# A change to a kernel

A Trainium2 kernel in raw Bass. Each change is traced through the code before it is run; then its result is given, and at the end why.

## The inputs

From the reference program:

~~~python
kernel_name = 'mk_prb_d2_jaxref_r8_a6f717'
~~~

The reference program's inputs, by name, type and shape:

~~~text
L0_attn_hidden_states: float32 [4, 512, 256]
L0_attn_Wq: float32 [256, 256]
L0_attn_Wk: float32 [256, 256]
L0_attn_Wv: float32 [256, 256]
L0_attn_Wo: float32 [256, 256]
L0_attn_gate: float32 [1, 16, 1, 1]
L0_ffn_gate_w: float32 [8, 256]
L0_ffn_gate_proj: float32 [8, 176, 256]
L0_ffn_up_proj: float32 [8, 176, 256]
L0_ffn_down_proj: float32 [8, 256, 176]
L1_attn_log_decay: float32 [16]
L1_attn_Wq: float32 [256, 256]
L1_attn_Wk: float32 [256, 256]
L1_attn_Wv: float32 [256, 256]
L1_attn_Wo: float32 [256, 256]
L1_attn_Wg1: float32 [256, 16]
L1_attn_Wg2: float32 [16, 256]
L1_attn_norm_w: float32 [256]
L1_ffn_w_router: float32 [256, 8]
L1_ffn_w_gate: float32 [8, 256, 512]
L1_ffn_w_up: float32 [8, 256, 512]
L1_ffn_w_down: float32 [8, 512, 256]
~~~

## The kernel

This version passes the check below. Parts that the changes do not touch are left out, as marked.

~~~python
from contextlib import ExitStack
import concourse.bass as bass
from concourse import mybir
F32 = mybir.dt.float32
F32R = mybir.dt.float32r
BF16 = mybir.dt.bfloat16
U32 = mybir.dt.uint32
I32 = mybir.dt.int32
ALU = mybir.AluOpType
ACT = mybir.ActivationFunctionType
AX_X = mybir.AxisListType.X
P = 128
BATCHES = 4
SEQ = 512
TOK = BATCHES * SEQ
TILES = SEQ // P
D = 256
KT = D // P
HEADS = 16
HD = D // HEADS
HG = 4
GROUPS = HEADS // HG
# ... lines 23 to 35 left out
CH = 128
VW = 32
# ... lines 38 to 47 left out
        mm = nc.tensor.matmul(out, al, bh, start=False, stop=last and i == n - 1, skip_group_check=True)
# ... lines 49 to 57 left out
class Norm:
    def __init__(self, nc, sb, sem, slots=1):
# ... lines 60 to 78 left out
    def moments(self, dve, b, xacc):
# ... lines 80 to 88 left out
        nc.vector.tensor_scalar(self.vare[:, at:at + TILES], self.mv[:, at:at + TILES, 1], EPS, None,
                                ALU.add).then_inc(self.vare_done, 1)
    def apply(self, dve, b, xacc, xn):
        nc, at = self.nc, self.at(b)
        dve.wait_ge(self.rstd_done, b + 1)
        for t in range(TILES):
            nc.vector.tensor_scalar(xn[:, t, :], self.rows(xacc, b, t), self.mv[:, at + t, 0:1], self.rstd[:, at + t:at + t + 1],
                                    ALU.subtract, ALU.mult).then_inc(self.xn_done, 1)
class Routing:
    def __init__(self, nc, sb, sem, slots=1):
# ... lines 99 to 110 left out
    def load(self, sp, io):
        sp.dma_start(self.iota8[:, :, :], io["iota8"].rearrange("p (t e) -> p t e", e=E)).then_inc(self.iota_in, 16)
# ... lines 113 to 133 left out
    def weigh_pair(self, dve, b, wts):
        nc, at = self.nc, self.at(b)
        dve.wait_ge(self.exp_done, b + 1)
        nc.vector.tensor_scalar(self.w1[:, at], self.gap[:, at], 1.0, None, ALU.add).then_inc(self.weighed, 1)
# ... lines 138 to 141 left out
        nc.vector.tensor_tensor(wts[1][:, bass.ds(b * TILES, TILES)], self.w2[:, at], self.gap[:, at],
                                ALU.mult).then_inc(self.weighed, 1)
class Dispatch:
    def __init__(self, nc, sb, sem, hot, ps, inrow, inblk=None, ids=None, posi=None, early=None):
# ... lines 146 to 149 left out
        self.causal, self.after, self.before = tmp("causal", [P, P]), tmp("after", [P, P]), sb("before", [P, 1])
# ... lines 151 to 167 left out
    def load(self, sp, io):
        for dst, src in ((self.causal, "causal"), (self.after, "after"), (self.before, "before")):
            sp.dma_start(dst[:, :], io[src]).then_inc(self.tables_in, 16)
# ... lines 171 to 173 left out
    def prepare(self, dve):
# ... lines 175 to 178 left out
        nc.vector.tensor_scalar(self.p1[:, :], self.before[:, :], -1.0, float(P), ALU.mult, ALU.add).then_inc(routed, 1)
        nc.vector.tensor_scalar(self.iota[:, :], self.after[:, 0:BLOCKS + 1], 1.0, None, ALU.subtract).then_inc(routed, 1)
        dve.wait_ge(routed, 3)
        nc.vector.tensor_scalar(self.pad[:, :], self.iota[:, :], float(P), self.p1[:, 0:1], ALU.mult, ALU.add).then_inc(routed, 1)
        nc.vector.tensor_scalar(self.over[:, :], self.after[:, 0:TOK // P], float(P), float(P), ALU.mult,
                                ALU.subtract).then_inc(routed, 1)
    def pick(self, dve):
        self.nc.vector.tensor_tensor(self.picks[:, :, :], self.hot[0][:, :, :], self.hot[1][:, :, :], ALU.add).then_inc(self.cast, 1)
# ... lines 187 to 197 left out
    def positions(self, dve):
# ... lines 199 to 205 left out
        nc.vector.tensor_reduce(self.nblk[:, :], self.above[:, :, :], AX_X, ALU.add).then_inc(routed, 1)
        dve.wait_ge(routed, 8)
        dve.wait_ge(self.ones_set, 2)
        nc.vector.tensor_tensor_scan(self.ends[:, :], self.ones8[:, :], self.nblk[:, :], 0.0, ALU.mult, ALU.add).then_inc(routed, 1)
# ... lines 210 to 212 left out
        nc.vector.tensor_scalar(self.base[:, :], self.base[:, :], float(P), 1.0, ALU.mult, ALU.subtract).then_inc(routed, 1)
        dve.wait_ge(routed, 11)
        nc.vector.tensor_tensor(self.place[:, :, :], self.ps[:, 0:T * E].rearrange("p (t e) -> p t e", e=E),
                                self.base[:, :].unsqueeze(1).to_broadcast((P, T, E)), ALU.add).then_inc(routed, 1)
        dve.wait_ge(routed, 12)
        for i in range(2):
            nc.vector.tensor_tensor(self.chosen[:, i * T:(i + 1) * T, :], self.hot[i][:, :, :], self.place[:, :, :],
                                    ALU.mult).then_inc(routed, 1)
        dve.wait_ge(routed, 14)
        nc.vector.tensor_reduce(self.pos[:, :], self.chosen[:, :, :], AX_X, ALU.add).then_inc(routed, 1)
# ... lines 223 to 228 left out
        nc.vector.tensor_scalar(self.blk1[:, :], self.blki[:, :], 1.0, None, ALU.add).then_inc(routed, 1)
        nc.vector.tensor_scalar(self.row1[:, :], self.rowi[:, :], 1.0, None, ALU.add).then_inc(routed, 1)
    def spread_ids(self, dve):
# ... lines 232 to 236 left out
        nc.vector.tensor_scalar(self.ids[:, :, 0:B], self.inblk[:, :, :], self.p1[:, 0:1], None, ALU.mult).then_inc(self.rows_done, 1)
        nc.vector.tensor_tensor(self.ids[:, :, B:2 * B], self.inblk[:, :, :],
                                self.iota[:, 0:PAIRS].unsqueeze(2).to_broadcast((P, PAIRS, B)), ALU.mult).then_inc(self.rows_done, 1)
# ... lines 240 to 246 left out
    def owners(self, dve):
# ... lines 248 to 251 left out
        nc.vector.tensor_reduce(self.whose[:, :], self.passed[:, :, :], AX_X, ALU.add).then_inc(routed, 1)
# ... lines 253 to 262 left out
    def tables(self, dve):
# ... lines 264 to 268 left out
        nc.vector.scalar_tensor_tensor(slot_id[:, :], inv[:, B:2 * B], float(P), inv[:, 0:B], ALU.mult, ALU.add).then_inc(routed, 1)
        dve.wait_ge(routed, 25)
        nc.vector.tensor_scalar(slot_pad[:, :], slot_id[:, :], 0.0, float(2 * TOK), ALU.is_equal, ALU.mult).then_inc(routed, 1)
        nc.vector.scalar_tensor_tensor(inv[:, 0:B], slot_id[:, :], 0.0, self.pad[:, :], ALU.is_equal, ALU.mult).then_inc(routed, 1)
        dve.wait_ge(routed, 27)
        nc.vector.tensor_tensor(slot_id[:, :], slot_id[:, :], inv[:, 0:B], ALU.add).then_inc(routed, 1)
        dve.wait_ge(routed, 28)
        nc.vector.scalar_tensor_tensor(put[:, :], slot_id[:, :], 1.0, slot_pad[:, :], ALU.subtract, ALU.add).then_inc(self.put_done, 1)
# ... lines 277 to 290 left out
def layer0_front(nc, io, scratch, keep):
    with ExitStack() as ctx:
        def sb(name, shape, dt=F32):
            return ctx.enter_context(nc.sbuf_tensor("a_" + name, shape, dt))
        def ps(name, shape):
            return ctx.enter_context(nc.psum_tensor("a_" + name, shape, F32))
        def sem(name):
            return stage_semaphore(nc, keep, "a_" + name)
# ... lines 299 to 301 left out
        ident, cos, sin = sb("ident", [P, P]), sb("cos", [P, SEQ]), sb("sin", [P, SEQ])
# ... lines 303 to 338 left out
        psT, psXH, psV = ps("psT", [P, 2, SEQ]), ps("psXH", [P, 2, SEQ]), ps("psV", [P, TILES, SEQ])
# ... lines 340 to 352 left out
        x_ps, xgT_done, mix_ps, silu_done, mult_done, h_ps, hT_done, y_ps, y_done = (
            sem(n) for n in ("x_ps", "xgT", "mix_ps", "silu", "mult", "h_ps", "hT", "y_ps", "y"))
        RAW, CONSTS, WEIGHTS, SET = 16 * 4, 16 * 3, 16 * 6, 4
# ... lines 356 to 368 left out
        def _(sp):
            def load_x(b):
                sp.dma_start(xacc[:, b * TILES:(b + 1) * TILES, :],
                             io["x"][b].rearrange("(t p) d -> p t d", p=P)).then_inc(x_in[b], 16)
# ... lines 373 to 388 left out
            sp.dma_start(ident[:, :], io["ident"]).then_inc(ident_in, 16)
            load_x(1)
            for dst, src in ((rawqk[:, :, 0:D], "Wq0"), (rawqk[:, :, D:2 * D], "Wk0"),
                             (rawv[:, :, 0:D], "Wv0"), (rawv[:, :, D:D + E], "router0")):
                sp.dma_start(dst, io[src].rearrange("(k p) n -> p k n", p=P)).then_inc(raw_in, 16)
# ... lines 394 to 402 left out
            for k in range(KT):
                for i, name in enumerate(("gate0", "up0")):
                    at = MIX + (2 * k + i) * F0
                    sp.dma_start(w[:, :, at:at + F0], io[name][k * P:(k + 1) * P, :].rearrange("p (e f) -> p e f", f=F0)).then_inc(w_in, 16)
                store_xn(2 + k)
            for k, rows in enumerate((P, F0 - P)):
                at = DOWN + k * D
                sp.dma_start(w[0:rows, :, at:at + D],
                             io["down0"].rearrange("(e f) n -> f e n", f=F0)[k * P:k * P + rows, :, :]).then_inc(w_in, 16)
            for dst, src in ((cos, "cos"), (sin, "sin"), (headmask, "headmask")):
                sp.dma_start(dst[:, :], io[src]).then_inc(consts_in, 16)
# ... lines 414 to 419 left out
        def _(pool):
# ... lines 421 to 464 left out
            nc.gpsimd.memset(v32[:, :, :, HD:HD + 1], 1.0).then_inc(set_done, 1)
            nc.gpsimd.memset(v32[:, :, :, HD + 1:VW], 0.0).then_inc(set_done, 1)
# ... lines 467 to 471 left out
        def _(act):
# ... lines 473 to 543 left out
            for dst, src in ((wv, rawv), (wqk, rawqk)):
                nc.scalar.activation(dst[0][:, :, :], src, ACT.Copy).then_inc(w_hi, 1)
# ... lines 546 to 557 left out
        def _(dve):
# ... lines 559 to 576 left out
            def mix(b, _):
                dve.wait_ge(mix_ps, b + 1)
                dve.wait_ge(silu_done, b + 1)
                nc.vector.tensor_tensor(h[b % 2][:, 0:F0], h[b % 2][:, 0:F0], psM[:, b % 2, F0:2 * F0], ALU.mult).then_inc(mult_done, 1)
# ... lines 581 to 585 left out
            def sine(n, i):
                if n == 0 and i == 0:
                    dve.wait_ge(consts_in, CONSTS)
# ... lines 589 to 593 left out
            def cosine(n, i):
                dve.wait_ge(sined, 2 * n + i + 1)
                nc.vector.tensor_tensor(qk[n][:, half(i), :], qk[n][:, half(i), :],
                                        cos[:, :].unsqueeze(1).to_broadcast((P, KT, SEQ)), ALU.mult).then_inc(cosined, 1)
            def rotate(n, i):
                dve.wait_ge(cosined, 2 * n + i + 1)
                nc.vector.tensor_tensor(qk[n][:, 2 * i, :], qk[n][:, 2 * i, :], crossed[:, 0, :], ALU.subtract)
                nc.vector.tensor_tensor(qk[n][:, 2 * i + 1, :], qk[n][:, 2 * i + 1, :], crossed[:, 1, :], ALU.add).then_inc(rotated, 1)
# ... lines 602 to 609 left out
            def feature(n, i):
                dve.wait_ge(exp_done, 2 * n + i + 1)
                nc.vector.scalar_tensor_tensor(feat[:, half(i), :], qk[n][:, half(i), :], 0.0, feat[:, half(i), :],
                                               ALU.max, ALU.add).then_inc(features, 1)
            def memory(n):
                dve.wait_ge(memory_ps, n + 1)
                for k in range(KT):
                    nc.vector.tensor_tensor(mem[:, n * KT + k, :], psT[:, 0, MW * k:MW * (k + 1)], headmask[:, :],
                                            ALU.mult).then_inc(memory_copied, 1)
# ... lines 619 to 667 left out
        def _(pe):
# ... lines 669 to 711 left out
            def memorise(n):
# ... lines 713 to 715 left out
                for k in range(KT):
                    for t in range(TILES):
                        mm = nc.tensor.matmul(psT[:, 0, MW * k:MW * (k + 1)], kf[n][:, t, k * P:(k + 1) * P],
                                              v32[:, t, HH * k:HH * (k + 1), 0:HD + 1], start=t == 0, stop=t == TILES - 1,
                                              skip_group_check=True)
# ... lines 721 to 786 left out
def middle(nc, io, scratch, keep):
    with ExitStack() as ctx:
        def sb(name, shape, dt=F32):
            return ctx.enter_context(nc.sbuf_tensor("b_" + name, shape, dt))
        def sem(name):
            return stage_semaphore(nc, keep, "b_" + name)
# ... lines 793 to 797 left out
        ident, identb = sb("ident", [P, P]), sb("identb", [P, P], BF16)
# ... lines 799 to 808 left out
        after, before = sb("after", [P, P]), sb("before", [P, 1])
# ... lines 810 to 819 left out
        scale, both = sb("scale", [P, 2, HEADS]), sb("both", [P, 2, D])
# ... lines 821 to 827 left out
        low, lowT, sg = sb("low", [P, TILES, HD]), sb("lowT", [HD, SEQ]), sb("sg", [P, TILES, D])
        qd, kd = sb("qd", [P, KT, SEQ]), sb("kd", [P, TILES, D])
# ... lines 830 to 834 left out
        psV = ctx.enter_context(nc.psum_tensor("b_psV", [P, SEQ], F32))
# ... lines 836 to 840 left out
        stack_in, max_in, max_out = sems("stack_in", GROUPS), sems("max_in", GROUPS), sem("max_out")
# ... lines 842 to 853 left out
        half_ps, half_done, rest_done, qd_done, kd_done = (
            sem(n) for n in ("half_ps", "half", "rest", "qd", "kd"))
# ... lines 856 to 862 left out
        CONSTS, WEIGHTS = 7 * 16, 7 * 16
# ... lines 864 to 884 left out
        def _(sp):
            def load(b, g):
                for op, dst, order in ((0, qst, Q_PARTS), (1, kst, K_PARTS)):
                    for i, part in enumerate(order):
                        row = (g % 2) * HG * HD
                        src = scratch["parts"][b, part, KT * op + g // 2, row:row + HG * HD, :]
                        sp.dma_start(dst[g][i * HD:(i + 1) * HD, :, :],
                                     src.rearrange("(h d) t -> d h t", d=HD)).then_inc(stack_in[g], 16)
                sp.dma_start(vst[g][:, :, :], scratch["v"][b, :, g * HG * VW:(g + 1) * HG * VW]
                             .rearrange("(t p) n -> p t n", p=P)).then_inc(stack_in[g], 16)
            def send_max(n, g, i, before=None):
                sp.wait_ge(nmT_copied, n)
                if before is not None:
                    sp.wait_ge(max_in[(g - 1) % GROUPS], before)
# ... lines 899 to 903 left out
            sp.dma_start(ident[:, :], io["ident"]).then_inc(ident_in, 16)
            load(0, 1)
            for dst, src in ((after[:, :], io["after"]), (rel[:, :], io["rel"]), (causal[:, :], io["causal"]),
# ... lines 907 to 909 left out
                sp.dma_start(dst, src).then_inc(consts_in, 16)
            routing.load(sp, io)
            for dst, src in ((rqk[:, :, 0:D], "Wq1"), (rqk[:, :, D:2 * D], "Wk1"), (rv, "Wv1"),
                             (rr[:, :, 0:E], "router1"), (rr[:, :, E:RW], "Wg1"),
                             (wo[:, :, :], "Wo0")):
                sp.dma_start(dst, io[src].rearrange("(k p) n -> p k n", p=P)).then_inc(weights_in, 16)
            sp.dma_start(wg2[:, :], io["Wg2"]).then_inc(weights_in, 16)
# ... lines 917 to 920 left out
            def attend(b, g, last, beside):
# ... lines 922 to 928 left out
                if not last:
                    sp.wait_ge(probs_used, TILES * (GROUPS * b + g + 1))
                    load(b + 1, g)
                beside(TILES - 1)
            def store_q(n):
                sp.wait_ge(qd_done, n + 1)
                sp.dma_start(scratch["qd"][n].rearrange("k p n -> p k n"), qd[:, :, :]).then_inc(stored, 16)
# ... lines 936 to 942 left out
            def store_gate(n):
                sp.wait_ge(gate_done, n + 1)
                sp.dma_start(scratch["sg"][n].rearrange("(t p) n -> p t n", p=P), sg[:, :, :]).then_inc(stored, 16)
# ... lines 946 to 960 left out
        def _(pool):
# ... lines 962 to 964 left out
            def combine(t):
                def step(n):
# ... lines 967 to 969 left out
                    nc.gpsimd.tensor_tensor(combined[:, t, :], both[:, 0, :], both[:, 1, :], ALU.add).then_inc(combined_done, 1)
                return step
            def decay_q(n):
# ... lines 973 to 975 left out
                nc.gpsimd.tensor_tensor(qd[:, :, :].rearrange("p k (c n) -> p k c n", n=CH),
                                        half[:, :, :].rearrange("p k (c n) -> p k c n", n=CH),
                                        qdec[:, :, :].unsqueeze(2).to_broadcast((P, KT, SEQ // CH, CH)), ALU.mult).then_inc(qd_done, 1)
            def fetch(n):
# ... lines 980 to 983 left out
                nc.gpsimd.tensor_tensor(y0_held[:, :], norm.neghalf[:, 0:1], norm.neghalf[:, 0:1], ALU.add).then_inc(y0_free, 1)
# ... lines 985 to 1007 left out
            pool.wait_ge(ones, GROUPS)
# ... lines 1009 to 1012 left out
            nc.gpsimd.memset(v32[:, :, :, HD:VW], 0.0).then_inc(padded, 1)
            for i, (dst, src) in enumerate(((wqk, rqk), (wv, rv), (wr, rr))):
                pool.wait_ge(w_hi, i + 1)
                nc.gpsimd.tensor_tensor(dst[1][:, :, :], src[:, :, :], dst[0][:, :, :].bitcast(F32), ALU.subtract).then_inc(w_lo, 1)
            pool.wait_ge(consts_in, CONSTS)
            pool.wait_ge(tables, TABLES)
            nc.gpsimd.tensor_tensor(decay[:, :, :], decay[:, :, :], causal[:, :].unsqueeze(1).to_broadcast((P, HEADS, CH)),
                                    ALU.mult).then_inc(masked, 1)
            loop(pool, attend, {0: (combine(0),), 1: (combine(1),), 2: (combine(2),), 3: (combine(3),), 6: (power,), 8: (fetch_next,), 10: (decay_q,), 11: (rest(0),), 12: (third,), 13: (rest(1),)})
        @block.scalar
        def _(act):
            def attend(b, g, last, beside):
                for k in range(TILES):
# ... lines 1026 to 1030 left out
                    for h in range(HG):
                        act.wait_ge(scores_ready, HG * (TILES * G + k) + h + 1)
                        nc.scalar.activation(probs[k % PSLOTS][:, h, :], psE[h % 2][:, :], ACT.Exp,
                                             scale=float(HD) ** -0.5).then_inc(scores_used[h % 2], 1)
# ... lines 1035 to 1065 left out
            act.wait_ge(consts_in, CONSTS)
# ... lines 1067 to 1070 left out
            nc.scalar.activation(cdec[:, :], ldrows[:, :], ACT.Exp, scale=float(CH)).then_inc(tables, 1)
# ... lines 1072 to 1075 left out
            for dst, src in ((wqk, rqk), (wv, rv), (wr, rr)):
                nc.scalar.activation(dst[0][:, :, :], src[:, :, :], ACT.Copy).then_inc(w_hi, 1)
# ... lines 1078 to 1080 left out
        def _(dve):
            def reduce(n, i, t):
                for h in range(HG):
                    dve.wait_ge(rows_ready, 16 * n + HG * t + h + 1)
# ... lines 1085 to 1095 left out
            def attend(b, g, last, beside):
                G = GROUPS * b + g
                ahead = not (last and g >= GROUPS - 2)
                for t in range(TILES):
                    if ahead:
                        reduce(G + 2, g % 2, t)
                    if t == 0 and not (last and g == GROUPS - 1):
                        dve.wait_ge(max_out, 16 * G)
                        dve.wait_ge(nmT_ready, G + 2)
                        nc.vector.tensor_copy(nmT[(g + 1) % 2][:, :], psN[0:2 * HG, :]).then_inc(nmT_copied, 1)
# ... lines 1106 to 1112 left out
            def weigh_terms(t):
                def step(n):
# ... lines 1115 to 1118 left out
                    nc.vector.reciprocal(scale[:, :, :], sums[:, :, :, HD]).then_inc(recips, 1)
                    dve.wait_ge(recips, T)
                    nc.vector.tensor_tensor(scale[:, :, :], scale[:, :, :], gates[:, :, :], ALU.mult).then_inc(scaled, 1)
                    dve.wait_ge(scaled, T)
                    dve.wait_ge(combined_done, T - 1)
                    nc.vector.tensor_tensor(both[:, :, :].rearrange("p a (h e) -> p a h e", e=HD), sums[:, :, :, 0:HD],
                                            scale[:, :, :].unsqueeze(3).to_broadcast((P, 2, HEADS, HD)), ALU.mult).then_inc(terms, 1)
# ... lines 1126 to 1133 left out
            def fold(t, n):
# ... lines 1135 to 1137 left out
                nc.vector.scalar_tensor_tensor(x, y0[:, t, :], y0_wts[:, 0, t:t + 1], x, ALU.mult, ALU.add).then_inc(y0_half, 1)
                dve.wait_ge(y0_half, 4 * n + t + 1)
                nc.vector.scalar_tensor_tensor(x, y0[:, TILES + t, :], y0_wts[:, 1, t:t + 1], x, ALU.mult, ALU.add).then_inc(y0_added, 1)
# ... lines 1141 to 1148 left out
            def residual(n):
# ... lines 1150 to 1152 left out
                nc.vector.tensor_tensor(x, psX[:, :, :].rearrange("p a (t n) -> p (a t) n", n=D), x, ALU.add).then_inc(residual_done, 1)
# ... lines 1154 to 1162 left out
            def decay_k(n):
                dve.wait_ge(k_ps, n + 1)
                dve.wait_ge(stored, STORES * n)
                nc.vector.tensor_tensor(kd[:, :, :].rearrange("p t (h e) -> p t h e", e=HD),
                                        psX[:, :, :].rearrange("p a (t h e) -> p (a t) h e", t=2, e=HD),
                                        kdec[:, :].unsqueeze(1).unsqueeze(3).to_broadcast((P, TILES, HEADS, HD)), ALU.mult).then_inc(kd_done, 1)
# ... lines 1169 to 1183 left out
            def copy_lowT(n):
                dve.wait_ge(lowT_ps, n + 1)
                nc.vector.tensor_copy(lowT[:, :], second(n)[0:HD, 1, :]).then_inc(lowT_done, 1)
# ... lines 1187 to 1208 left out
            nc.vector.tensor_copy(identb[:, :], ident[:, :]).then_inc(identb_done, 1)
# ... lines 1210 to 1212 left out
            for t in range(TILES):
                reduce(1, 1, t)
                if t == 0:
                    dve.wait_ge(nmT_ready, 1)
                    nc.vector.tensor_copy(nmT[0][:, :], psN[0:2 * HG, :]).then_inc(nmT_copied, 1)
            split_max(1, 1, reused=False)
            dve.wait_ge(g_done, 1)
            nc.vector.tensor_scalar(gates[:, 0, :], gates[:, 1, :], -1.0, 1.0, ALU.mult, ALU.add).then_inc(omg_done, 1)
# ... lines 1221 to 1231 left out
        def _(pe):
# ... lines 1233 to 1279 left out
            def heads(t):
                def step(n):
                    if t == 0:
                        pe.wait_ge(out_copied, GROUPS * (n + 1))
# ... lines 1284 to 1287 left out
                    elif t == 1:
                        for used in rows_used:
                            pe.wait_ge(used, 2 * TILES * GROUPS * BATCHES)
# ... lines 1291 to 1344 left out
            def turn_low(n):
                pe.wait_ge(low_done, n + 1)
                for t in range(TILES):
                    mm = nc.tensor.transpose(second(n)[0:HD, 1, t * P:(t + 1) * P], low[:, t, :], ident[:, :])
                mm.then_inc(lowT_ps, 1)
            def project_gate(n):
# ... lines 1351 to 1354 left out
                for t in range(TILES):
                    mm = nc.tensor.matmul(second(n)[:, t // 2, (t % 2) * D:(t % 2 + 1) * D], lowT[:, t * P:(t + 1) * P],
                                          wg2[:, :], start=True, stop=True, skip_group_check=True)
                mm.then_inc(gate_ps, 1)
            def turn_k(n):
                pe.wait_ge(half_done, 2 * n + 2)
                for t in range(TILES):
                    for k in range(KT):
                        at = t % 2 * D + k * P
                        mm = nc.tensor.transpose(psX[:, t // 2, at:at + P], half[:, k, t * P:(t + 1) * P], ident[:, :])
# ... lines 1365 to 1378 left out
            for t in range(TILES):
                rows(0, 0, t, 0, range(HG))
            pe.wait_ge(identb_done, 1)
            for t in range(TILES):
                rows(1, 1, t, 0, range(HG))
                if t == 0:
                    turn_max(0, 0)
            pe.wait_ge(ones, GROUPS)
            def ready():
                pe.wait_ge(consts_in, CONSTS)
# ... lines 1389 to 1393 left out
NC = SEQ // CH
CHUNKS = BATCHES * NC
UPDATES = NC - 1
CSLOTS = 3
WCOLS = KT * H1 * 2 + HT1 * D
def main_order():
    steps = [("scores", 0, g) for g in range(GROUPS)]
    for n in range(CHUNKS):
        ahead = [("scores", n + 1, g) if n + 1 < CHUNKS else ("rest", n, g) for g in range(GROUPS)]
# ... lines 1403 to 1415 left out
def layer1_main(nc, io, scratch, keep, out):
    with ExitStack() as ctx:
        def sb(name, shape, dt=F32):
            return ctx.enter_context(nc.sbuf_tensor("d_" + name, shape, dt))
        def ps(name, shape):
            return ctx.enter_context(nc.psum_tensor("d_" + name, shape, F32))
        def sem(name):
            return stage_semaphore(nc, keep, "d_" + name)
        def sems(name, n):
            return [sem(f"{name}{i}") for i in range(n)]
        xacc, wts = keep["xacc"], keep["wts"]
        take, put, expert = (keep["routes"][n] for n in ("take", "put", "expert"))
        decay, cdec = keep["decay"], keep["cdec"]
        w = sb("w", [P, E, WCOLS])
        GATE, UP, DOWN = 0, KT * H1, 2 * KT * H1
        xg = [sb(f"xg{i}", [P, D]) for i in range(XSLOTS)]
        xT = [sb(f"xT{i}", [P, KT, P]) for i in range(2)]
        hidden = sb("hidden", [P, 4, H1])
# ... lines 1434 to 1440 stand in the diff
        kd, sg, qd = ([sb(f"{n}{s}", [P, D]) for s in range(CSLOTS)] for n in ("kd", "sg", "qd"))
        probs = [sb(f"probs{g}", [P, HG * CH]) for g in range(GROUPS)]
        headsT = sb("headsT", [P, GROUPS * CH])
        state, update = sb("state", [P, KT, P]), sb("update", [P, KT, P])
        o, sq, ss, rs = sb("o", [P, D]), sb("sq", [P, D]), sb("ss", [P, HEADS]), sb("rs", [P, HEADS])
# ... lines 1446 to 1451 stand in the diff
        x_ps, xT_done, gate_ps, silu_done, up_ps, mult_done, h_ps, hT_done, y_ps, y_done = (
            sem(n) for n in ("x_ps", "xT", "gate_ps", "silu", "up_ps", "mult", "h_ps", "hT", "y_ps", "y"))
        neghalf_set = sem("neghalf")
# ... lines 1455 to 1465 stand in the diff
            for kind, n, s in order:
                if kind in parts:
                    parts[kind](n, s)
        def updates_before(n):
            return UPDATES * (n // NC) + n % NC
        def states_before(n):
            return (UPDATES - 1) * (n // NC) + max(n % NC - 1, 0)
        block = ctx.enter_context(nc.Block())
        @block.sync
        def _(sp):
            def load_weights(e):
                for name, at, k in (("gate1", GATE, KT), ("up1", UP, KT), ("down1", DOWN, HT1)):
                    n = KT * H1
                    sp.dma_start(w[:, e:e + 1, at:at + n].rearrange("p a (k n) -> p (a k) n", k=k),
                                 io[name][e].rearrange("(k p) n -> p k n", p=P)).then_inc(w_in[e], 16)
# ... lines 1481 to 1483 left out
            def load_stacks(n):
                s, b, t = n % CSLOTS, n // NC, slice(n % NC * CH, (n % NC + 1) * CH)
                if n >= CSLOTS:
                    sp.wait_ge(gated[s], n // CSLOTS)
                for op, dst, parts in ((0, qst, Q_PARTS), (1, kst, K_PARTS)):
                    for i, part in enumerate(parts):
                        sp.dma_start(dst[s][i * HD:(i + 1) * HD, :, :],
                                     scratch["parts1"][b, part, KT * op:KT * (op + 1), :, t]
                                     .rearrange("k (h d) t -> d (k h) t", d=HD)).then_inc(chunk_in[s], 16)
            def load_rest(n):
                s, b, t = n % CSLOTS, n // NC, slice(n % NC * CH, (n % NC + 1) * CH)
                sp.dma_start(v[s][:, :, :].rearrange("p h w -> p (h w)"), scratch["v1"][b, t, :]).then_inc(chunk_in[s], 16)
                sp.dma_start(kd[s][:, :], scratch["kd"][b, t, :]).then_inc(chunk_in[s], 16)
                sp.dma_start(sg[s][:, :], scratch["sg"][b, t, :]).then_inc(chunk_in[s], 16)
                sp.dma_start(qd[s][:, :].rearrange("p (k n) -> p k n", k=KT),
                             scratch["qd"][b, :, :, t].rearrange("k p n -> p k n")).then_inc(chunk_in[s], 16)
            def load_chunk(n):
                load_stacks(n)
                load_rest(n)
            sp.dma_start(ident[:, :], io["ident"]).then_inc(ident_in, 16)
            load_weights(0)
            load_stacks(0)
# ... lines 1506 to 1512 stand in the diff
            load_chunk(1)
            weights_loaded(1)
            load_weights(2)
            load_chunk(2)
            load_weights(3)
            weights_loaded(2)
            for e in range(4, E):
                load_weights(e)
                weights_loaded(e - 1)
            weights_loaded(E - 1)
            for n in range(CSLOTS, CHUNKS):
                load_chunk(n)
            for s in range(YSLOTS):
                sp.wait_ge(put_out[s], 16 * ((BLOCKS - 1 - s) // YSLOTS + 1))
# ... lines 1527 to 1560 left out
        def _(act):
# ... lines 1562 to 1576 left out
            def own(n, _):
                act.wait_ge(probs_used, n + 1)
                act.wait_ge(out_ps, n)
                nc.scalar.activation(headsT[:, :], ps0[:, :], ACT.Copy).then_inc(heads_copied, 1)
            def turn_normed(n, _):
                act.wait_ge(normT_ps, n + 1)
                act.wait_ge(o_ps, n)
                nc.scalar.activation(normT[:, :, :], psT.rearrange("p (k n) -> p k n", k=KT), ACT.Copy).then_inc(normT_done, 1)
            walk({"own": own, "turn_normed": turn_normed, "gate": gate, "turn_h": turn_h, "down": down})
        @block.vector
        def _(dve):
# ... lines 1588 to 1590 left out
            def up(b, _):
                dve.wait_ge(up_ps, b + 1)
                dve.wait_ge(silu_done, b + 1)
                nc.vector.tensor_tensor(h[b % 2], h[b % 2], psU[:, :], ALU.mult).then_inc(mult_done, 1)
            def weigh(n, g):
                dve.wait_ge(scores_ps[g], n + 1)
                dve.wait_ge(probs_used, n)
                nc.vector.tensor_tensor(probs[g][:, :], (ps1 if g % 2 else ps0)[:, :],
                                        decay[:, HG * g:HG * g + HG, :].rearrange("p h c -> p (h c)"),
                                        ALU.mult).then_inc(probs_done[g], 1)
            def take_update(n):
                c = n % NC
                if c == NC - 1:
                    return
                dve.wait_ge(consts_in, CONSTS)
                dve.wait_ge(update_ps, updates_before(n) + 1)
                nc.vector.tensor_tensor((update if c else state)[:, :, :], ps1[:, 0:KT * P].rearrange("p (k n) -> p k n", k=KT),
                                        blockmask[:, :].unsqueeze(1).to_broadcast((P, KT, P)), ALU.mult).then_inc(update_done, 1)
# ... lines 1609 to 1615 stand in the diff
                    for k in range(KT):
                        last = nc.vector.scalar_tensor_tensor(state[:, k, :], state[:, k, :], cdec[:, k:k + 1], update[:, k, :],
                                                              ALU.mult, ALU.add)
                    last.then_inc(state_done, 1)
                dve.wait_ge(gated[s], n // CSLOTS + 1)
                nc.vector.tensor_tensor(sq[:, :], o[:, :], o[:, :], ALU.mult).then_inc(squared, 1)
                dve.wait_ge(squared, n + 1)
                nc.vector.tensor_reduce(ss[:, :], sq[:, :].rearrange("p (h d) -> p h d", d=HD), AX_X, ALU.add).then_inc(summed, 1)
                dve.wait_ge(summed, n + 1)
                nc.vector.tensor_scalar(ss[:, :], ss[:, :], 1.0 / HD, EPS, ALU.mult, ALU.add).then_inc(ss_done, 1)
            def normalise(n, _):
                dve.wait_ge(rs_done, n + 1)
                nc.vector.tensor_tensor(o[:, :].rearrange("p (h d) -> p h d", d=HD), o[:, :].rearrange("p (h d) -> p h d", d=HD),
                                        rs[:, :].unsqueeze(2).to_broadcast((P, HEADS, HD)), ALU.mult).then_inc(scaled, 1)
                dve.wait_ge(scaled, n + 1)
                dve.wait_ge(normT_ps, n)
                nc.vector.tensor_tensor(normed[:, :], o[:, :], normw[:, :], ALU.mult).then_inc(normed_done, 1)
            def residual(n, _):
                dve.wait_ge(o_ps, n + 1)
                nc.vector.tensor_tensor(xacc[:, n, :], psO, xacc[:, n, :], ALU.add).then_inc(o_done, 1)
# ... lines 1636 to 1638 left out
            def combine(b, _):
                dve.wait_ge(back_in[b], 32)
                dve.wait_ge(o_done, TILES * (b + 1))
                for i in range(2):
                    if i:
                        dve.wait_ge(half_added, b + 1)
                    for t in range(TILES):
                        n = b * TILES + t
                        last = nc.vector.scalar_tensor_tensor(xacc[:, n, :], w[:, b, (i * TILES + t) * D:(i * TILES + t + 1) * D],
                                                              wts[i][:, n:n + 1], xacc[:, n, :], ALU.mult, ALU.add)
# ... lines 1649 to 1652 left out
        def _(pe):
            owner = {}
            def turn(b, _):
# ... lines 1656 to 1661 left out
                for k in range(KT):
                    mm = nc.tensor.transpose(psX[:, k * P:(k + 1) * P], xg[s][:, k * P:(k + 1) * P], ident[:, :])
# ... lines 1664 to 1683 left out
            def turn_h(b, _):
# ... lines 1685 to 1687 left out
                for k in range(HT1):
                    mm = nc.tensor.transpose(psH[:, k * P:(k + 1) * P], h[b % 2][:, k * P:(k + 1) * P], ident[:, :])
                mm.then_inc(h_ps, 1)
            def down(b, _):
                pe.wait_ge(hT_done, b + 1)
                if b:
                    pe.wait_ge(y_done, b)
                for k in range(HT1):
                    mm = nc.tensor.matmul(psY[:, 0:D], hT[b % 2][:, k, :], weights(b, DOWN + k * D, D),
                                          start=k == 0, stop=k == HT1 - 1)
                mm.then_inc(y_ps, 1)
            def scores(n, g):
                s = n % CSLOTS
                if g == 0:
                    pe.wait_ge(chunk_in[s], CHUNK_IN * (n // CSLOTS + 1))
                    if n:
# ... lines 1704 to 1709 stand in the diff
                    mm = nc.tensor.matmul((ps1 if g % 2 else ps0)[:, i * CH:(i + 1) * CH], kst[s][:, HG * g + i, :],
                                          qst[s][:, HG * g + i, :], start=True, stop=True, skip_group_check=True)
                mm.then_inc(scores_ps[g], 1)
            def own(n, _):
                for g in range(GROUPS):
                    pe.wait_ge(probs_done[g], n + 1)
                for g in range(GROUPS):
                    for i in range(HG):
                        mm = nc.tensor.matmul(ps0[VW * i:VW * (i + 1), g * CH:(g + 1) * CH], v[n % CSLOTS][:, HG * g + i, :],
                                              probs[g][:, i * CH:(i + 1) * CH], start=True, stop=True,
                                              tile_position=(0, VW * i), skip_group_check=True)
                mm.then_inc(probs_used, 1)
            def updates(n):
                if n % NC == NC - 1:
                    return
                pe.wait_ge(probs_done[GROUPS - 1], n + 1)
                for k in range(KT):
                    mm = nc.tensor.matmul(ps1[:, k * P:(k + 1) * P], kd[n % CSLOTS][:, k * P:(k + 1) * P],
                                          v[n % CSLOTS][:, k * HH:(k + 1) * HH, 0:HD], start=True, stop=True, skip_group_check=True)
                mm.then_inc(update_ps, 1)
            def outputs(n, _):
                c = n % NC
                updates(n)
                pe.wait_ge(consts_in, CONSTS)
                pe.wait_ge(heads_copied, n + 1)
                if c == 1:
# ... lines 1736 to 1748 stand in the diff
                pe.wait_ge(normT_done, n)
                for k in range(KT):
                    mm = nc.tensor.transpose(psT[:, k * P:(k + 1) * P], normed[:, k * P:(k + 1) * P], ident[:, :])
                mm.then_inc(normT_ps, 1)
            def project(n, _):
                pe.wait_ge(normT_done, n + 1)
                pe.wait_ge(o_done, n)
                for k in range(KT):
                    mm = nc.tensor.matmul(psO, normT[:, k, :], wo[:, k, :], start=k == 0, stop=k == KT - 1, skip_group_check=True)
                mm.then_inc(o_ps, 1)
            walk({"scores": scores, "own": own, "outputs": outputs, "turn_normed": turn_normed, "project": project,
                  "turn": turn, "gate": gate, "up": up, "turn_h": turn_h, "down": down})
def two_layers(nc, io, out):
    with ExitStack() as ctx:
        def sb(name, shape, dt=F32):
            return ctx.enter_context(nc.sbuf_tensor(name, shape, dt))
        def dram(name, shape, dt=F32):
            return nc.dram_tensor("scratch_" + name, shape, dt, kind="Internal").ap()
        scratch = {
            "xn0": dram("xn0", (BATCHES, SEQ, D)),
            "ys0": dram("ys0", (BLOCKS * P, D)),
            "v": dram("v", (BATCHES, SEQ, HEADS * VW)),
            "qf": dram("qf", (BATCHES, KT, P, SEQ)),
            "parts": dram("parts", (BATCHES, 3, 2 * KT, P, SEQ), BF16),
            "max": dram("max", (2 * HG, SEQ), BF16),
            "v1": dram("v1", (BATCHES, SEQ, HEADS * VW)),
            "kd": dram("kd", (BATCHES, SEQ, D)),
            "qd": dram("qd", (BATCHES, KT, P, SEQ)),
            "parts1": dram("parts1", (BATCHES, 3, 2 * KT, P, SEQ), BF16),
            "sg": dram("sg", (BATCHES, SEQ, D)),
# ... lines 1779 to 1782 left out
        with ExitStack() as inner:
# ... lines 1784 to 1786 left out
            layer0_front(nc, io, scratch, keep)
# ... lines 1788 to 1794 left out
            keep["decay"] = inner.enter_context(nc.sbuf_tensor("decay", [P, HEADS, CH], F32))
            keep["cdec"] = inner.enter_context(nc.sbuf_tensor("cdec", [P, KT], F32))
            middle(nc, io, scratch, keep)
            end_stage(nc, keep)
            layer1_main(nc, io, scratch, keep, out)
def constants():
# ... lines 1801 to 1804 left out
    c['ident'] = np.eye(128, dtype=np.float32)
    c['cos'], c['sin'] = np.cos(f).astype(np.float32), np.sin(f).astype(np.float32)
    c['blockmask'] = (p[:, None] // 16 == p[None, :] // 16).astype(np.float32)
    c['headmask'] = np.repeat((p[:, None] // 16 == np.arange(8)[None, :]).astype(np.float32), 17, axis=1)
    c['iota8'] = np.tile(np.arange(8, dtype=np.float32), (128, 4))
    sel = np.zeros((128, 4, 17), np.float32)
    for g in range(4):
        for j in range(17):
            sel[32 * g + j, g, j] = 1
    c['sel17'] = sel.reshape(128, 68)
    c['sel16'] = np.ascontiguousarray(sel[:, :, :16]).reshape(128, 64)
    c['rel'] = np.maximum(p[None, :] - p[:, None], 0).astype(np.float32)
    c['causal'] = (p[None, :] >= p[:, None]).astype(np.float32)
    c['after'] = np.tile((p + 1).astype(np.float32), (128, 1))
    c['before'] = (127 - p).astype(np.float32)[:, None].copy()
    return c
def layout(g):
# ... lines 1822 to 1833 left out
    arrays["log_decay_rows"] = C(np.repeat(g["L1_attn_log_decay"].reshape(KT, HH), HD, axis=1).T)
# ... lines 1835 to 1839 left out
def kernel(**inputs):
# ... lines 1841 to 1846 left out
    io = {}
    for name, a in arrays.items():
        io[name] = nc.dram_tensor(f"in_{name}_dram", a.shape, mybir.dt.from_np(a.dtype), kind="ExternalInput").ap()
# ... lines 1850 to 1853 left out
~~~

## The check

Each version is built for the chip and then run in the instruction-level simulator with its race detector on. The run must end, and the outputs must be finite and agree with the reference within bounds. A version can fail by a data race, a semaphore race, a deadlock, NaN or inf, wrong values, a read of memory that it has not written, or a refusal by the build. The simulator fills memory that was never written with NaN and refuses most reads of bytes that still belong to an earlier tile.

## Change 1, to the kernel above

~~~diff
--- before.py
+++ after.py
@@ -1434,7 +1434,7 @@
         h = [hidden[:, i, :] for i in range(2)]
         hT = [hidden[:, 2 + i, :].rearrange("p (k n) -> p k n", n=P) for i in range(2)]
         y = [sb(f"y{i}", [P, D]) for i in range(YSLOTS)]
-        ident, sel, blockmask = sb("ident", [P, P]), sb("sel", [P, HG * HD]), sb("blockmask", [P, P])
+        ident, blockmask = sb("ident", [P, P]), sb("blockmask", [P, P])
         normw, neghalf, wo = sb("normw", [P, D]), sb("neghalf", [P, HEADS]), sb("wo", [P, KT, D])
         qst, kst = ([sb(f"{n}{s}", [STACK, HEADS, CH], BF16) for s in range(CSLOTS)] for n in ("qst", "kst"))
         v = [sb(f"v{s}", [P, HEADS, VW]) for s in range(CSLOTS)]
@@ -1446,6 +1446,7 @@
         normed, normT = sb("normed", [P, D]), sb("normT", [P, KT, P])
         psG, psU, psH, psY, psX = (ps(n, [P, SEQ]) for n in ("psG", "psU", "psH", "psY", "psX"))
         ps0, ps1, ps2 = (ps(f"ps{i}", [P, SEQ]) for i in range(3))
+        spread = ps0[:, :].rearrange("p (h w) -> p h w", w=VW)
         psT, psO = ps2[:, 0:KT * P], ps2[:, KT * P:KT * P + D]
         ident_in, consts_in, w_in, w_ready = sem("ident_in"), sem("consts"), sems("w_in", E), sem("w_ready")
         gathered, put_out = sems("gathered", XSLOTS), sems("put_out", YSLOTS)
@@ -1455,11 +1456,12 @@
         chunk_in, gated = sems("chunk_in", CSLOTS), sems("gated", CSLOTS)
         scores_ps, probs_done, probs_used = sems("scores_ps", GROUPS), sems("probs", GROUPS), sem("probs_used")
         heads_copied, update_ps, update_done, state_done = (sem(n) for n in ("heads_copied", "update_ps", "update", "state"))
+        carried = sem("carried")
         out_ps, squared, summed, ss_done, rs_done = (sem(n) for n in ("out_ps", "squared", "summed", "ss", "rs"))
         scaled, normed_done, normT_ps, normT_done, o_ps, o_done = (
             sem(n) for n in ("scaled", "normed", "normT_ps", "normT", "o_ps", "o"))
         back_in, half_added, added, stored = sems("back_in", BATCHES), sem("half_added"), sem("added"), sem("stored")
-        CONSTS = 16 * 4
+        CONSTS = 16 * 3
         CHUNK_IN = 16 * (2 * len(Q_PARTS) + 4)
         order = main_order()
         def walk(parts):
@@ -1506,7 +1508,7 @@
             weights_loaded(0)
             load_rest(0)
             load_weights(1)
-            for dst, src in ((sel[:, :], io["sel16"]), (blockmask[:, :], io["blockmask"]),
+            for dst, src in ((blockmask[:, :], io["blockmask"]),
                              (normw[:, :], io["norm_w"].to_broadcast((P, D))),
                              (wo[:, :, :], io["Wo1"].rearrange("(k p) n -> p k n", p=P))):
                 sp.dma_start(dst, src).then_inc(consts_in, 16)
@@ -1609,7 +1611,14 @@
             def gate_out(n):
                 s, c = n % CSLOTS, n % NC
                 dve.wait_ge(out_ps, n + 1)
-                nc.vector.tensor_tensor(o[:, :], ps0[:, 0:D], sg[s][:, :], ALU.mult).then_inc(gated[s], 1)
+                mixed = o[:, :].rearrange("p (h d) -> p h d", d=HD)
+                if c:
+                    nc.vector.tensor_copy(o[:, :], ps1[:, D:2 * D]).then_inc(carried, 1)
+                    dve.wait_ge(carried, 2 * (n - n // NC) - 1)
+                    nc.vector.tensor_tensor(mixed, spread[:, :, 0:HD], mixed, ALU.add).then_inc(carried, 1)
+                    dve.wait_ge(carried, 2 * (n - n // NC))
+                nc.vector.tensor_tensor(mixed, mixed if c else spread[:, :, 0:HD],
+                                        sg[s][:, :].rearrange("p (h d) -> p h d", d=HD), ALU.mult).then_inc(gated[s], 1)
                 if 0 < c < NC - 1:
                     dve.wait_ge(update_done, updates_before(n) + 1)
                     dve.wait_ge(state_done, states_before(n))
@@ -1704,6 +1713,8 @@
                         pe.wait_ge(gated[(n - 1) % CSLOTS], (n - 1) // CSLOTS + 1)
                 elif g == 1:
                     pe.wait_ge(update_done, updates_before(n))
+                    if n:
+                        pe.wait_ge(gated[(n - 1) % CSLOTS], (n - 1) // CSLOTS + 1)
                 else:
                     pe.wait_ge(probs_done[g - 2], n + 1)
                 for i in range(HG):
@@ -1736,13 +1747,12 @@
                     pe.wait_ge(update_done, updates_before(n))
                 elif c:
                     pe.wait_ge(state_done, states_before(n))
+                for g in range(GROUPS):
+                    mm = nc.tensor.transpose(ps0[:, g * CH:(g + 1) * CH], headsT[:, g * CH:(g + 1) * CH], ident[:, :])
                 if c:
                     for k in range(KT):
-                        nc.tensor.matmul(ps0[:, k * P:(k + 1) * P], qd[n % CSLOTS][:, k * P:(k + 1) * P], state[:, k, :],
-                                         start=k == 0, stop=False, skip_group_check=True)
-                for g in range(GROUPS):
-                    mm = nc.tensor.matmul(ps0[:, g * HG * HD:(g + 1) * HG * HD], headsT[:, g * CH:(g + 1) * CH], sel[:, :],
-                                          start=c == 0 and g == 0, stop=g == GROUPS - 1, skip_group_check=True)
+                        mm = nc.tensor.matmul(ps1[:, D + k * P:D + (k + 1) * P], qd[n % CSLOTS][:, k * P:(k + 1) * P],
+                                              state[:, k, :], start=True, stop=True, skip_group_check=True)
                 mm.then_inc(out_ps, 1)
             def turn_normed(n, _):
                 pe.wait_ge(normed_done, n + 1)
~~~

### Trace

1. The diff, hunk by hunk.
   - SBUF `sel` [P, 64] is dropped; `ident` and `blockmask` stay.
   - `spread` is a view of `ps0` as (16 heads, 32 columns).
   - A semaphore `carried` is added. `CONSTS` goes from 64 to 48.
   - The `sel16` load is dropped from the `consts_in` loop.
   - `gate_out` for c>0 copies `ps1[:, D:2*D]` to `o`, adds `spread[:, :, 0:HD]`, then multiplies by `sg`. For c=0 it multiplies `spread` directly.
   - `scores` with g=1 gains a wait on `gated` of chunk n-1.
   - `outputs` makes four transposes of `headsT` into `ps0`. For c>0 two matmuls of `qd` and `state` go into `ps1[:, D:2*D]`, and `out_ps` follows the last instruction.

2. Constants. The remaining loop has `blockmask`, `normw` and `wo`: three DMAs of 16 make 48, equal to `CONSTS`. The only printed user of `sel` was the removed matmul. `outputs` still waits for `consts_in`. For `ident`, `sp.dma_start(ident[:, :], io["ident"])` counts on `ident_in`. The printed lines do not show PE's wait for it, because the starts of `turn` and of the PE block are left out. In the issue order of the sync queue `ident` comes first, but that is no completion order. The existing transposes of `normed` and `xg` use the same tile. This point is left to unprinted lines.

3. Index map of the transposes. `own` puts head 4g+i at partitions 32i..32i+31 and columns g*128..g*128+127 of `ps0`. `headsT` copies all of that. Transposing block g gives out[token, g*128 + 32i + w], which is column 32*(4g+i)+w. `spread` splits columns as (h w) with w=32, so h=4g+i and `0:HD` takes the 16 values. For g=3, i=3: column 384+96=480=32*15. The layout matches `sg` and `o` as (h d). All 128 partitions of `headsT` were written because `v` has 32 columns per head. The old `sel` matmul contracted over all 128 partitions, so a NaN in the padding would have spread through that sum.

4. Arithmetic of the carry. Are the two sums still whole? `qd` x `state` for k=0 fills `ps1` columns 256..383, and k=1 fills 384..511, each with `start=True, stop=True`. The second start clears written-bits of the bank but not data, as the PSUM page of the Trainium skill says, and nothing accumulates there. The DVE adds the two parts. Each DVE instruction has at most one PSUM input (`ps1`; `spread`; then SBUF only, or `spread` with `sg`), which is legal. Values hold.

5. `carried` counts. n=1: waits 2*(1-0)-1=1, then 2. n=2: 3, 4. n=3: 5, 6. n=4 has c=0 and skips. n=5: 2*(5-1)-1=7, then 8. n=15: 2*(15-3)-1=23, then 24. Twelve chunks with two increments give 24. All increments are by the DVE, each before its wait. No stall and no ambiguity.

6. Reuse of `ps0`. The transposes start after `heads_copied >= n+1`, so ACT has finished reading. `scores(n+1, 0)` waits for `gated` of n, whose increment is on the final multiply, after the last read of `spread`. For c=0 the multiply itself reads `spread`. Closed.

7. Reuse of `ps1` columns 256..511 by the next chunk. `scores(n+1, 1)` writes the whole of `ps1`. The added wait on `gated[(n) % CSLOTS] >= n//CSLOTS+1` follows the DVE copy. It repeats the g=0 wait on the same queue, so it adds no cycle. Before the carry, `weigh(n, 3)` read `ps1`; `updates(n)` waits for `probs_done[3] >= n+1`, and for c=3 `own` waited for the same. Closed.

8. `ps1` within one chunk. `[P, SEQ]` F32 is 2 KiB per partition, exactly one bank. The update sits in columns 0..255 and the carry in 256..511 of that bank. Who else touches the bank while PE writes the carry? `take_update(n)` on the DVE reads `ps1[:, 0:KT * P]` after `update_ps >= updates_before(n)+1`, and increments `update_done` at its end.

9. Is that read ordered before the carry matmuls? Take n=1. PE runs `updates(1)`: two matmuls, `update_ps` becomes 2. Then it waits for `consts_in`, `heads_copied >= 2`, and, for c=1, `update_done >= updates_before(1)` = 1, which is the update of chunk 0. `take_update(1)` raises it to 2, and that is not required. The transposes go to `ps0`, then the carry is written to `ps1`.

10. Could another wait cover it? `heads_copied` comes from ACT's `own`, which waits for `probs_used >= n+1` and `out_ps >= n`: neither comes from `take_update(n)`. For n=2 the wait is `state_done >= states_before(2)` = 1, the state of chunk 1. For n=3 no update is taken, so that chunk is clean; for c=0 there is no carry.

11. Could the read instead come after the carry, by the DVE's own order? `gate_out(n)` for c=1, 2 waits for `update_done >= updates_before(n)+1`, which only `take_update(n)` supplies on the same queue. So `take_update(n)` has to stand before that wait. The printed body of `gate_out` holds no call between its `out_ps` wait and this one, so `take_update(n)` is issued before `gate_out(n)` and does not depend on `out_ps >= n+1`. The read of columns 0..255 and the PE write of columns 256..511 are therefore unordered.

12. Do disjoint columns excuse it? The PSUM page states that a TensorE write and a VectorE read on one bank and quadrant collide even at disjoint columns, and that ordering must be kept by bank. Both accesses span all 128 partitions, so all quadrants meet. The old code put the carry in `ps0`, where the DVE was not reading then.

13. Weighing. Indices, counts, constants and reuse between chunks hold. The one fault is the `ps1` bank shared by the carry write and `take_update`'s read at c=1 and c=2, first at n=1, with no semaphore between them. Real timing may separate them, since the carry waits for the ACT copy and four transposes, but the ordering is missing on every schedule. The forecast is a data race of the bank-conflict kind.

Verdict before the run: it fails with a data race (chance of passing: 15 in 100).

### Result

The version failed with a data race.

~~~text
PsumBankConflict: PSUM bank conflict (core 0): DVE READ(d_ps1) and the earlier PE WRITE(d_ps1) both use PSUM bank 6, partitions 0-31, and nothing orders them: the earlier instruction is PE instruction #2236 and engine DVE is only synchronized with PE instructions through #2230.
Prior Instruction I-11062 :  PE Matmult out=[dt.float32@d_ps1_set+384:[[512, 128], [1, 128]]] in=[dt.float32@d_state_set+128:[[256, 128], [1, 128]], dt.float32@d_qd1_set+128:[[256, 128], [1, 128]]] start_tensor_calc=True stop_tensor_calc=True tile_size=(128, 128) tile_position=(0, 0)  update:S[d_out_ps]++1
Current Instruction I-9775 : DVE TensorTensor wait:S[d_update_ps]>=2 out=[dt.float32@d_update_set:[[256, 128], [1, 256]]] in=[dt.float32@d_ps1_set:[[512, 128], [1, 256]], dt.float32@d_blockmask_set:[[128, 128], [0, 2], [1, 128]]] op=AluOpType.mult  update:S[d_update]++1
~~~

## Trying a fix

Steps 9 to 12 found it, and step 9 gives n=1. PE #2236 is the k=1 carry matmul; #2230 ends `updates(1)`, which `d_update_ps>=2` covers. The carry needs `update_done >= updates_before(n + 1)`, waited for after the transposes.

~~~diff
--- before.py
+++ after.py
@@ -1751,4 +1751,5 @@
                     mm = nc.tensor.transpose(ps0[:, g * CH:(g + 1) * CH], headsT[:, g * CH:(g + 1) * CH], ident[:, :])
                 if c:
+                    pe.wait_ge(update_done, updates_before(n + 1))
                     for k in range(KT):
                         mm = nc.tensor.matmul(ps1[:, D + k * P:D + (k + 1) * P], qd[n % CSLOTS][:, k * P:(k + 1) * P],
~~~

For n=1, 2, 3 the wait asks for 2, 3, 3, so the read of `take_update(n)` ends before the carry write, and c=3 asks for no update that never comes. The risk is a deadlock, but `take_update(n)` needs only `update_ps`, already sent, and likely stands before `gate_out(n)` on the DVE. The other `ps0` and `ps1` uses have waits; a left-out line could still hide a fault. Chance of passing: 88 in 100.

The patched version passed the check.

The run confirms that the added wait orders the carry after `take_update(n)`'s read and brings no deadlock; the patched version was not run on a chip. It is a cure, and the carry stays in `ps1`. At c=3 the new wait adds nothing, since `state_done` already implies the count. The try was not exact in saying that `take_update(n)` needs only `update_ps`: it also waits for `consts_in`, which PE has already waited for in `outputs`. The try called the place of `take_update(n)` likely; the call order is left out, but at c=1 and c=2 the printed wait of `gate_out(n)` for `update_done` needs `take_update(n)` before it on the same queue.

## Why change 1 failed

The PSUM page of the Trainium skill supplies the rule: a TensorE write and a VectorE read on one bank and quadrant collide even at disjoint columns. Before the change the carry went to `ps0`, and the next write of `ps1` after `updates(n)` was in `scores(n+1, 1)`, which waits for `update_done` to reach `updates_before(n+1)`. By that page, a chip on which the two overlap in time raises `PSUM_COLLISION`, and the read can return wrong data; this was not run on a chip.

The trace in hindsight. The forecast was right. Steps 8 and 9 decided it, with the shared bank and a wait that stops at the previous chunk's count; steps 10 to 12 ruled out another order and the excuse of disjoint columns. The message confirms that chunk 1 is the first. The recounts hold: 48 for `CONSTS`, 24 for `carried`, and `states_before(2)` = 1.

Step 2 left PE's wait for `ident` to left-out lines. Step 11 inferred the place of `take_update` from `gate_out`'s waits, since the full order is left out. The patched version keeps transposes that use `ident` and passed the simulator.

To carry over. When a matmul result moves into unused columns of a PSUM bank, check that every read or write of that bank by another engine, in the quadrants the matmul writes, is ordered against the matmul: a wait for the previous chunk's count does not cover this chunk's read.
